# A change to a kernel

A Trainium2 kernel in raw Bass. Each change is traced through the code before it is run; then its result is given, and at the end why.

## The inputs

From the reference program:

~~~python
kernel_name = 'mk_xattn_ffn_d1_seqx_r4_0f6ec2'
~~~

The reference program's inputs, by name, type and shape:

~~~text
x: float32 [16, 256, 256]
ctx_1024: float32 [16, 256, 256]
L0_ffn_w_gate: float32 [704, 256]
L0_ffn_w_up: float32 [704, 256]
L0_ffn_w_down: float32 [256, 704]
~~~

## The kernel

This version passes the check below. Parts that the changes do not touch are left out, as marked.

~~~python
import concourse.bass as bass
from concourse import mybir
from contextlib import ExitStack
fp32 = mybir.dt.float32
bf16 = mybir.dt.bfloat16
int32 = mybir.dt.int32
ALU = mybir.AluOpType
ACT = mybir.ActivationFunctionType
AX = mybir.AxisListType
B, S, D = 16, 256, 256
H, DK = 16, 16
QT = S // 128
FI = 704
BLK = 16
TILES = B * QT
NT = 6
FH = FI // 2
HG = 4
NG = H // HG
EPS = 1e-5
PROD = 6 * DK
MAGIC, ONE, UP, TINY = 2.0 ** 22, 1 + 2.0 ** -21, 1 + 2.0 ** -23, 1e-12
WCOLS = 3 * NT * D
WS = WCOLS // B
LOTS = 8 + NT
ROWS = PROD + 2
RING = 4
CONSTS = 8
AHEAD = 24
LEAD = 3
class Step:
    def __init__(self, first, count, period, i=None):
        self.first, self.count, self.period, self.i = first, count, period, i
    def item(self, off):
        t = self.first + off
        return t if self.i is None else self.i * self.period + t
    def times(self, off, per, more=0):
        t = max(per * (self.first + off) + more, 0)
        return t if self.i is None else self.i * (self.period * per) + t
    def turn(self, off, ring, per=1):
        t = per * ((self.first + off) // ring + 1)
        return t if self.i is None else self.i * (self.period // ring * per) + t
    def slot(self, off, ring):
        return (self.first + off) % ring
    def has(self, off):
        return 0 <= self.first + off < self.count
def steps(eng, body, begin, start, turns, period, end, count):
    for t in range(begin, start):
        body(Step(t, count, period))
    with eng.Fori(0, turns) as i:
        for c in range(period):
            body(Step(start + c, count, period, i))
    for t in range(start + turns * period, end):
        body(Step(t, count, period))
def attention_steps(eng, body, start=1):
    steps(eng, body, -LEAD, start, (B - LEAD - 1) // RING, RING, B - 1, B)
def ffn_steps(eng, body):
    steps(eng, body, 0, 5, (TILES - 8) // 2, 2, TILES + 3, TILES)
def program(nc, x, ctx_in, wg_in, wu_in, wd_in, out):
    x_d = x.rearrange("b (q p) c -> p (b q) c", p=128)
    c_d = ctx_in.rearrange("b (q p) c -> p (b q) c", p=128)
    o_d = out.rearrange("b (q p) c -> p (b q) c", p=128)
    es = ExitStack()
    with es:
        def sb(name, shape, dt=fp32):
            return es.enter_context(nc.sbuf_tensor(name, shape, dt))
        def pb(name, shape, dt=fp32):
            return es.enter_context(nc.psum_tensor(name, shape, dt))
        def sem(name):
            return es.enter_context(nc.semaphore(name))
        X1 = sb("X1", [128, TILES * D])
        W = sb("W", [128, WCOLS])
        WN = [W[:, m * NT * D:(m + 1) * NT * D].rearrange("p (r c) -> p r c", c=D) for m in range(2)]
        WD = W[:, 2 * NT * D:].rearrange("p (r c) -> p r c", r=2)
        WC = sb("WC", [128, WS])
# ... lines 76 to 78 left out
        below = sb("below", [128, 1])
        mhalf, ones = sb("mhalf", [128, QT]), sb("ones", [128, (ROWS - PROD) * H * S // 128], bf16)
        C = [sb(f"C{r}", [128, QT, D]) for r in range(RING)]
        QN = sb("QN", [128, QT, 2, DK, H // 2])
        REST = sb("REST", [128, QT, 2, DK, H // 2])
        KB = [sb(f"KB{r}", [128, 3, QT, 2, DK, H // 2], bf16) for r in range(2)]
        QB = [sb(f"QB{r}", [128, 3, QT, 2, DK, H // 2], bf16) for r in range(2)]
        KP = [sb(f"KP{r}", [128, 3, 512], bf16) for r in range(2)]
        QP = [sb(f"QP{r}", [128, 3, 512], bf16) for r in range(2)]
        KS = [sb(f"KS{r}", [128, H, S], bf16) for r in range(RING)]
        QS = [sb(f"QS{r}", [128, H, S], bf16) for r in range(RING)]
        VA = [sb(f"VA{r}", [128, QT, H, 32]) for r in range(2)]
        P = [sb(f"P{r}", [128, HG, QT, S]) for r in range(2)]
        OT = [sb(f"OT{r}", [128, NG, S]) for r in range(2)]
        stats = sb("stats", [128, QT, 6])
        mv = sb("mv", [128, QT, 2])
        ve = [sb(f"ve{r}", [128, QT]) for r in range(2)]
        rstd = [sb(f"rstd{r}", [128, QT]) for r in range(2)]
        MF = [sb(f"MF{r}", [128, QT, H]) for r in range(2)]
        MP = [sb(f"MP{r}", [128, QT, 2, H], bf16) for r in range(2)]
        MT = [sb(f"MT{r}", [2 * H, S], bf16) for r in range(2)]
        rden = sb("rden", [128, H])
        onrm = [sb(f"onrm{q}", [128, H, DK]) for q in range(QT)]
        fstats, fmv = sb("fstats", [128, 6]), [sb(f"fmv{r}", [128, 2]) for r in range(2)]
        fve = [sb(f"fve{r}", [128, 1]) for r in range(2)]
        frstd = [sb(f"frstd{r}", [128, 1]) for r in range(2)]
        xmax, xscale, xinv = ([sb(f"{n}{r}", [128, D // BLK]) for r in range(2)] for n in ("xmax", "xscale", "xinv"))
        hmax, hscale, hinv = ([sb(f"{n}{r}", [128, FI // BLK]) for r in range(2)] for n in ("hmax", "hscale", "hinv"))
        def carve(stack, *widths):
            words, at, carved = stack[:, :, :].rearrange("p h t -> p (h t)").bitcast(fp32), 0, []
            for w in widths:
                carved.append(words[:, at:at + w])
                at += w
            return carved
        WTR = [carve(z, 2 * FI)[0].rearrange("p (k c) -> p k c", k=2) for z in (KS[0], QS[0])]
        WDT = carve(KS[1], NT * D)[0].rearrange("p (k c) -> p k c", c=D)
        XN0, XN1, XC0, XC1, XQ0, XQ1, XT0, XT1 = carve(QS[1], *[D] * 8)
        XN = [XN0, XN1]
        XC = [XC0, XC1]
        XQ = [XQ0, XQ1]
        XT = [z.rearrange("p (k c) -> p k c", k=2) for z in (XT0, XT1)]
        (HN0, HC0, SG0), (HN1, HC1, SG1) = (carve(z, FI, FI, FH) for z in (KS[2], QS[2]))
        HN = [HN0, HN1]
        HC = [HC0, HC1]
        SG = [SG0, SG1]
        (HQ0, HQ1, OB0), (HT0, HT1, OB1) = (carve(z, NT * 128, NT * 128, D) for z in (KS[3], QS[3]))
        HQ = [HQ0, HQ1]
        HT = [z.rearrange("p (k c) -> p k c", k=NT) for z in (HT0, HT1)]
        OB = [OB0, OB1]
        SC = [pb(f"SC{r}", [128, QT, S]) for r in range(3)]
        MX = [pb(f"MX{r}", [128, QT, S]) for r in range(2)]
        PV = pb("PV", [128, 2, S])
        T = pb("T", [128, 2, 512])
        TA, TB = T[:, 0, :], T[:, 1, :]
        TA16, TB16 = TA.bitcast(bf16), TB.bitcast(bf16)
        GP = [MX[0][:, :, :].rearrange("p q s -> p (q s)")[:, 0:FH], SC[0][:, :, :].rearrange("p q s -> p (q s)")[:, 0:FH]]
        UPP = [PV[:, :, :].rearrange("p q s -> p (q s)")[:, 0:FH], SC[1][:, :, :].rearrange("p q s -> p (q s)")[:, 0:FH]]
        DP = SC[2][:, 0, :]
        XP = MX[1][:, 0, :].rearrange("p (k c) -> p k c", k=2)
        HP = T[:, :, :].rearrange("p a (b c) -> p (a b) c", c=128)[:, 0:NT, :]
        loaded = [sem(f"loaded{r}") for r in range(RING)]
        stacked = [sem(f"stacked{r}") for r in range(RING)]
        m_stacked = [sem(f"m_stacked{r}") for r in range(2)]
        consts = sem("consts")
        ve_ready, rstd_ready, qn_ready = sem("ve_ready"), sem("rstd_ready"), sem("qn_ready")
        stats_seq, parts_seq = sem("stats_seq"), sem("parts_seq")
        k_tr, q_tr, m_tr, o_tr = sem("k_tr"), sem("q_tr"), sem("m_tr"), sem("o_tr")
        k_parts, q_parts = sem("k_parts"), sem("q_parts")
        k_out, q_out = sem("k_out"), sem("q_out")
        v_ready = sem("v_ready")
        mx_ready, mx_done = sem("mx_ready"), sem("mx_done")
        m_hi, m_parts, mt_ready = sem("m_hi"), sem("m_parts"), sem("mt_ready")
        sc_ready, exp_done = sem("sc_ready"), sem("exp_done")
        pv_done, pv_out = sem("pv_done"), sem("pv_out")
        o_den, o_norm, x1_ready = sem("o_den"), sem("o_norm"), sem("x1_ready")
        w_zeroed, w_loaded = sem("w_zeroed"), sem("w_loaded")
        w_seq, w_scaled, w_abs, w_c, w_grid, w_done = (sem(n) for n in
            ("w_seq", "w_scaled", "w_abs", "w_c", "w_grid", "w_done"))
        ones_ready, ones_out = sem("ones_ready"), sem("ones_out")
        w_tr, w_out = sem("w_tr"), sem("w_out")
        zeroed = sem("zeroed")
        h_abs, x_abs = sem("h_abs"), sem("x_abs")
        f_seq, fve_ready, frstd_ready = sem("f_seq"), sem("fve_ready"), sem("frstd_ready")
        x_seq, xc_ready, x_pool, xq_ready = sem("x_seq"), sem("xc_ready"), sem("x_pool"), sem("xq_ready")
        xp_ready, xt_ready, gu_ready, silu_done, h_done = (sem(n) for n in
            ("xp_ready", "xt_ready", "gu_ready", "silu_done", "h_done"))
        h_seq, hc_ready, h_pool, hq_ready = sem("h_seq"), sem("hc_ready"), sem("h_pool"), sem("hq_ready")
        hp_ready, ht_ready, down_ready, out_ready = (sem(n) for n in ("hp_ready", "ht_ready", "down_ready", "out_ready"))
        stored = [sem(f"stored{r}") for r in range(2)]
        passed = sem("passed")
        block = es.enter_context(nc.Block())
        def tiles(b):
            return bass.ds(b * (QT * D), QT * D)
        def gate(eng):
            eng.sem_inc(passed, 1)
        def by_parity(cols):
            return cols.rearrange("p (a e d) -> p e d a", e=2, d=DK)
        def tile(t):
            return X1[:, bass.ds(t * D, D)]
        def blocks(z):
            return z.rearrange("p (b k) -> p b k", k=BLK)
        def each(z):
            return z.unsqueeze(2).to_broadcast([128, z.shape[1], BLK])
        lots = []
        for m in range(2):
            for k in range(2):
                for a in range(2):
                    rs = range(3 * a, 3 * a + 3)
                    lots.append((WTR[m][:, k, 384 * a:min(FI, 384 * a + 384)],
                                 [WN[m][0:min(128, FI - 128 * r), r, 128 * k:128 * (k + 1)] for r in rs]))
        for c in range(NT):
            lots.append((WDT[:, c, :], [WD[:, r, 128 * c:128 * (c + 1)] for r in range(2)]))
        def w_bank(n):
            return MX[n % 2][:, :, :].rearrange("p q s -> p (q s)")
        def wslice(st, off):
            return W[:, bass.ds(st.item(off) * WS, WS)]
        @block.sync
        def _(sp):
            def load(b, r):
                sp.dma_start(X1[:, tiles(b)].rearrange("p (q c) -> p q c", q=QT),
                             x_d[:, bass.ds(b * QT, QT), :]).then_inc(loaded[r], 16)
                sp.dma_start(C[r][:, :, :], c_d[:, bass.ds(b * QT, QT), :]).then_inc(loaded[r], 16)
            def stack(dst, parts, order, r):
                for j, p in enumerate(order):
                    sp.dma_start(dst[DK * j:DK * (j + 1), :, :].rearrange("d h t -> d (h t)"),
                                 parts[:, p, :]).then_inc(stacked[r], 16)
# ... lines 205 to 218 left out
            def attention_step(st):
                if st.first >= 0 and st.has(RING):
                    sp.wait_ge(v_ready, st.times(0, 1, 1))
                    gate(sp)
                    load(st.item(RING), st.slot(RING, RING))
                if st.has(LEAD):
                    r = st.slot(LEAD, RING)
                    sp.wait_ge(k_out, st.times(LEAD, 3, 3))
                    gate(sp)
                    sp.wait_ge(sc_ready, st.times(0, H, 1))
                    gate(sp)
                    stack(KS[r], KP[st.slot(LEAD, 2)], (0, 1, 2, 0, 1, 0), r)
                if st.has(1):
                    sp.wait_ge(mt_ready, st.times(1, 1, 1))
                    gate(sp)
                    r = st.slot(1, 2)
                    sp.dma_start(QS[st.slot(1, RING)][PROD:ROWS, :, :].rearrange("d h t -> d (h t)"),
                                 MT[r][:, :]).then_inc(m_stacked[r], 16)
                if st.has(LEAD):
                    sp.wait_ge(q_out, st.times(LEAD, 3, 3))
                    gate(sp)
                    stack(QS[r_q(st)], QP[st.slot(LEAD, 2)], (0, 0, 0, 1, 1, 2), r_q(st))
            def r_q(st):
                return st.slot(LEAD, RING)
            def ffn_step(st):
                if st.has(-3):
                    r = st.slot(-3, 2)
                    sp.wait_ge(out_ready, st.times(-3, 1, 1))
                    gate(sp)
                    sp.dma_start(o_d[:, bass.ds(st.item(-3), 1), :].rearrange("p a c -> p (a c)"),
                                 OB[r][:, :]).then_inc(stored[r], 16)
            attention_steps(sp, attention_step, start=0)
            for t in (-3, -2):
                ffn_step(Step(t, TILES, 2))
            attention_step(Step(B - 1, B, RING))
            ffn_step(Step(-1, TILES, 2))
            attention_step(Step(B, B, RING))
            ffn_steps(sp, ffn_step)
            for r in range(2):
                sp.wait_ge(stored[r], 16 * (TILES // 2))
        @block.gpsimd
        def _(pool):
            nc.gpsimd.memset(WN[0][64:128, NT - 1, :], 0.0).then_inc(w_zeroed, 1)
            nc.gpsimd.memset(WN[1][64:128, NT - 1, :], 0.0).then_inc(w_zeroed, 1)
            pool.wait_ge(w_zeroed, 2)
            for r in range(2):
                nc.gpsimd.memset(WD[:, r, FI:], 0.0).then_inc(w_zeroed, 1)
            pool.wait_ge(w_zeroed, 4)
            nc.gpsimd.memset(ident[:, :], 0.0).then_inc(consts, 1)
            nc.gpsimd.memset(identb[:, :], 0.0).then_inc(consts, 1)
            pool.wait_ge(consts, 2)
            for m in (ident, identb):
                nc.gpsimd.affine_select(out=m[:, :], in_=m[:, :], compare_op=ALU.not_equal, fill=1.0,
                                        base=0, pattern=[[-1, 128]], channel_multiplier=1).then_inc(consts, 1)
            nc.gpsimd.memset(below[:, :], -MAGIC * ONE).then_inc(consts, 1)
            nc.gpsimd.memset(mhalf[:, :], -0.5).then_inc(consts, 1)
            for r, first in enumerate((sc_ready, o_tr)):
                nc.gpsimd.memset(VA[r][:, :, :, DK:DK + 1], 1.0).then_inc(first, 1)
            pool.wait_ge(sc_ready, 1)
            pool.wait_ge(o_tr, 1)
            for r in range(2):
                nc.gpsimd.memset(VA[r][:, :, :, DK + 1:32], 0.0).then_inc(consts, 1)
            pool.wait_ge(consts, CONSTS)
            def split(source, parts, seq, done, st):
                for q in range(QT):
                    nc.gpsimd.tensor_scalar(parts[:, 0, q, :, :, :], source(q), 1.0, 0.0,
                                            ALU.mult, ALU.add).then_inc(parts_seq, 1)
                pool.wait_ge(parts_seq, st.times(LEAD, 10, seq + 2))
                for q in range(QT):
                    nc.gpsimd.tensor_tensor(REST[:, q, :, :, :], source(q), parts[:, 0, q, :, :, :],
                                            ALU.subtract).then_inc(parts_seq, 1)
                rest = REST[:, :, :, :, :].rearrange("p q e d a -> p (q e d a)")
                second, third = (parts[:, n, :, :, :, :].rearrange("p q e d a -> p (q e d a)") for n in (1, 2))
                pool.wait_ge(parts_seq, st.times(LEAD, 10, seq + 4))
                gate(pool)
                nc.gpsimd.tensor_scalar(second, rest, 1.0, 0.0, ALU.mult, ALU.add).then_inc(parts_seq, 1)
                pool.wait_ge(parts_seq, st.times(LEAD, 10, seq + 5))
                nc.gpsimd.tensor_tensor(third, rest, second, ALU.subtract).then_inc(done, 1)
            def attention_step(st):
                if st.has(LEAD):
                    r, rc = st.slot(LEAD, 2), st.slot(LEAD, RING)
                    pool.wait_ge(loaded[rc], st.turn(LEAD, RING, 32))
                    pool.wait_ge(k_tr, st.times(LEAD - 2, 2, 2))
                    pool.wait_ge(q_parts, st.times(LEAD, 1))
                    gate(pool)
                    split(lambda q: by_parity(C[rc][:, q, :]), KB[r], 0, k_parts, st)
                    pool.wait_ge(ve_ready, st.times(LEAD, 1, 1))
                    nc.gpsimd.tensor_tensor(rstd[r][:, :], ve[r][:, :], mhalf[:, :], ALU.pow).then_inc(rstd_ready, 1)
                if st.has(1):
                    r, rc = st.slot(1, 2), st.slot(1, RING)
                    pool.wait_ge(loaded[rc], st.turn(1, RING, 32))
                    pool.wait_ge(pv_done, st.times(0, NG))
                    gate(pool)
                    nc.gpsimd.tensor_scalar(VA[r][:, :, :, 0:DK],
                                            C[rc][:, :, :].rearrange("p q (h d) -> p q h d", d=DK),
                                            1.0, 0.0, ALU.mult, ALU.add).then_inc(v_ready, 1)
                if st.has(LEAD):
                    r = st.slot(LEAD, 2)
                    pool.wait_ge(qn_ready, st.times(LEAD, QT, QT))
                    pool.wait_ge(q_tr, st.times(LEAD - 2, 2, 2))
                    pool.wait_ge(k_parts, st.times(LEAD, 1, 1))
                    gate(pool)
                    split(lambda q: QN[:, q, :, :, :], QB[r], 5, q_parts, st)
                if st.has(LEAD - 1):
                    ws = wslice(st, LEAD - 1)
                    pool.wait_ge(w_c, st.times(LEAD - 1, 1, 1))
                    gate(pool)
                    nc.gpsimd.tensor_tensor(ws, ws, WC[:, :], ALU.add).then_inc(w_grid, 1)
                    pool.wait_ge(w_grid, st.times(LEAD - 1, 2, 1))
                    gate(pool)
                    nc.gpsimd.tensor_tensor(ws, ws, WC[:, :], ALU.subtract).then_inc(w_grid, 1)
                    pool.wait_ge(w_grid, st.times(LEAD - 1, 2, 2))
                    gate(pool)
                    nc.gpsimd.tensor_tensor(blocks(ws), blocks(ws), each(wscale[st.slot(LEAD - 1, 2)][:, :]),
                                            ALU.mult).then_inc(w_done, 1)
                if st.has(LEAD):
                    ws = wslice(st, LEAD)
                    pool.wait_ge(w_seq, st.times(LEAD, 4, 4))
                    gate(pool)
                    nc.gpsimd.tensor_tensor(blocks(ws), blocks(ws), each(winv[:, :]), ALU.mult).then_inc(w_scaled, 1)
                if st.has(-1):
                    for q in range(QT):
                        xt = X1[:, bass.ds(st.item(-1) * (QT * D) + q * D, D)]
                        pool.wait_ge(o_norm, st.times(-1, QT, q + 1))
                        nc.gpsimd.tensor_tensor(xt, xt, onrm[q][:, :, :].rearrange("p h d -> p (h d)"),
                                                ALU.add).then_inc(x1_ready, 1)
            def grid(z, c, sem_, wait_sem, st, off):
                pool.wait_ge(wait_sem, st.times(off, 1, 1))
                nc.gpsimd.tensor_tensor(z, z, c, ALU.add).then_inc(sem_, 1)
                pool.wait_ge(sem_, st.times(off, 2, 1))
                nc.gpsimd.tensor_tensor(z, z, c, ALU.subtract).then_inc(sem_, 1)
            def ffn_step(st):
                if st.has(-1) and st.first < TILES:
                    r = st.slot(-1, 2)
                    grid(HN[r][:, :], HC[r][:, :], h_pool, hc_ready, st, -1)
                if st.has(2):
                    r = st.slot(2, 2)
                    grid(XN[r][:, :], XC[r][:, :], x_pool, xc_ready, st, 2)
                    pool.wait_ge(x_pool, st.times(2, 2, 2))
                    pool.wait_ge(xp_ready, st.times(1, 1))
                    nc.gpsimd.tensor_tensor(blocks(XQ[r][:, :]), blocks(XN[r][:, :]), each(xscale[r][:, :]),
                                            ALU.mult).then_inc(xq_ready, 1)
                if st.has(3):
                    r = st.slot(3, 2)
                    pool.wait_ge(fve_ready, st.times(3, 1, 1))
                    nc.gpsimd.tensor_tensor(frstd[r][:, :], fve[r][:, :], mhalf[:, 0:1], ALU.pow).then_inc(frstd_ready, 1)
            attention_steps(pool, attention_step)
            for t in (-3, -2):
                ffn_step(Step(t, TILES, 2))
            attention_step(Step(B - 1, B, RING))
            ffn_step(Step(-1, TILES, 2))
            attention_step(Step(B, B, RING))
            pool.wait_ge(sc_ready, B * H + 1)
            for r in range(2):
                nc.gpsimd.memset(HQ[r][:, FI:], 0.0).then_inc(zeroed, 1)
            ffn_steps(pool, ffn_step)
        @block.scalar
        def _(act):
            def part_out(parts, n, tr, out_sem, st):
                rs = st.slot(LEAD - 2, RING)
                act.wait_ge(tr, st.times(LEAD, 2, 1 + n // 2))
                if n == 0 and st.first + LEAD >= 2:
                    act.wait_ge(stacked[rs], st.turn(LEAD - 2, RING, 192))
                nc.scalar.activation(parts[:, n, :], (TA16[:, 0:512], TA16[:, 512:], TB16[:, 0:512])[n],
                                     ACT.Copy).then_inc(out_sem, 1)
            def exp(st, g, j):
                if not st.has(0):
                    return
                h = HG * g + j
                act.wait_ge(sc_ready, st.times(0, H, h + 2))
                if j == 0:
                    act.wait_ge(pv_done, st.times(0, NG, g - 1))
                nc.scalar.activation(P[g % 2][:, j, :, :], SC[h % 3][:, :, :], ACT.Exp,
                                     scale=0.25).then_inc(exp_done, 1)
            def evacuate(st, off, half):
                r = st.slot(off, 2)
                act.wait_ge(pv_done, st.times(off, NG, 2 * half + 2))
                if half == 0:
                    act.wait_ge(o_tr, st.times(off - 1, 2, 1))
                nc.scalar.activation(OT[r][:, 2 * half:2 * half + 2, :], PV[:, :, :], ACT.Copy).then_inc(pv_out, 1)
            def attention_step(st):
                for g in range(NG):
                    for j in range(HG):
                        exp(st, g, j)
                        if (g, j) == (0, 1) and st.has(LEAD - 1):
                            act.wait_ge(w_scaled, st.times(LEAD - 1, 1, 1))
                            act.wait_ge(w_grid, st.times(LEAD - 1, 2))
                            nc.scalar.activation(WC[:, :], wslice(st, LEAD - 1), ACT.Abs, scale=MAGIC).then_inc(w_abs, 1)
                        if (g, j) == (1, 0) and st.has(LEAD):
                            part_out(KP[st.slot(LEAD, 2)], 0, k_tr, k_out, st)
                        if (g, j) == (1, 2) and st.has(LEAD):
                            part_out(KP[st.slot(LEAD, 2)], 1, k_tr, k_out, st)
                        if (g, j) == (1, 0) and st.has(LEAD):
                            part_out(KP[st.slot(LEAD, 2)], 2, k_tr, k_out, st)
                        if (g, j) == (0, 2) and st.has(-1):
                            evacuate(st, -1, 1)
                        if (g, j) == (2, 3) and st.has(0):
                            evacuate(st, 0, 0)
                        if (g, j) == (3, 1) and st.has(LEAD):
                            part_out(QP[st.slot(LEAD, 2)], 0, q_tr, q_out, st)
                        if (g, j) == (3, 3) and st.has(LEAD):
                            part_out(QP[st.slot(LEAD, 2)], 1, q_tr, q_out, st)
                        if (g, j) == (3, 3) and st.has(LEAD):
                            part_out(QP[st.slot(LEAD, 2)], 2, q_tr, q_out, st)
            def silu(st, a):
                act.wait_ge(gu_ready, st.times(0, 4, 2 * a + 1))
                act.wait_ge(h_done, st.times(-1, 2, a + 1))
                nc.scalar.activation(SG[a][:, :], GP[a], ACT.Silu).then_inc(silu_done, 1)
            def ffn_step(st):
                if st.has(0):
                    silu(st, 0)
                if st.has(-1) and st.first < TILES:
                    r = st.slot(-1, 2)
                    act.wait_ge(h_abs, st.times(-1, 2, 1))
                    nc.scalar.activation(HC[r][:, :], HC[r][:, :], ACT.Relu, bias=below[:, :]).then_inc(h_abs, 1)
                    act.wait_ge(h_abs, st.times(-1, 2, 2))
                    nc.scalar.activation(HC[r][:, :], HC[r][:, :], ACT.Copy, bias=MAGIC * ONE).then_inc(hc_ready, 1)
                if st.has(-2):
                    r = st.slot(-2, 2)
                    act.wait_ge(hp_ready, st.times(-2, 1, 1))
                    act.wait_ge(down_ready, st.times(-3, 1))
                    nc.scalar.activation(HT[r][:, :, :], HP, ACT.Copy).then_inc(ht_ready, 1)
                if st.has(1):
                    r = st.slot(1, 2)
                    act.wait_ge(xp_ready, st.times(1, 1, 1))
                    act.wait_ge(gu_ready, st.times(0, 4))
                    nc.scalar.activation(XT[r][:, :, :], XP, ACT.Copy).then_inc(xt_ready, 1)
                if st.has(2):
                    r = st.slot(2, 2)
                    act.wait_ge(x_seq, st.times(2, 6, 6))
                    nc.scalar.activation(XC[r][:, :], XN[r][:, :], ACT.Abs, scale=MAGIC).then_inc(x_abs, 1)
                if st.has(0):
                    silu(st, 1)
                    r = st.slot(0, 2)
                    act.wait_ge(h_seq, st.times(0, 5, 5))
                    nc.scalar.activation(HC[r][:, :], HN[r][:, :], ACT.Abs, scale=MAGIC).then_inc(h_abs, 1)
            attention_steps(act, attention_step)
            for t in (-3, -2):
                ffn_step(Step(t, TILES, 2))
            attention_step(Step(B - 1, B, RING))
            attention_step(Step(B, B, RING))
            ffn_step(Step(-1, TILES, 2))
            ffn_steps(act, ffn_step)
        @block.vector
        def _(dve):
            nc.vector.memset(ones[:, :], 1.0).then_inc(ones_ready, 1)
            def maximum(st, g, j):
                off, h = divmod(HG * g + j + AHEAD, H)
                if not st.has(off):
                    return
                dve.wait_ge(mx_ready, st.times(off, H, h + 1))
                nc.vector.tensor_reduce(MF[st.slot(off, 2)][:, :, h:h + 1], MX[h % 2][:, :, :], AX.X, ALU.max,
                                        negate=True).then_inc(mx_done, 1)
            def statistics(st):
                b, rc = st.item(LEAD), st.slot(LEAD, RING)
                dve.wait_ge(loaded[rc], st.turn(LEAD, RING, 32))
                for q in range(QT):
                    nc.vector.bn_stats(stats[:, q, :], X1[:, bass.ds(b * (QT * D) + q * D, D)]).then_inc(stats_seq, 1)
            def aggregate(st):
                for q in range(QT):
                    dve.wait_ge(stats_seq, st.times(LEAD, 4, 2))
                    gate(dve)
                    nc.vector.bn_aggr(mv[:, q, :], stats[:, q, :]).then_inc(stats_seq, 1)
            def variance(st):
                dve.wait_ge(stats_seq, st.times(LEAD, 4, 4))
                nc.vector.tensor_scalar(ve[st.slot(LEAD, 2)][:, :], mv[:, :, 1], EPS, None, ALU.add).then_inc(ve_ready, 1)
            def normalise(st, q):
                r, b = st.slot(LEAD, 2), st.item(LEAD)
                dve.wait_ge(rstd_ready, st.times(LEAD, 1, 1))
                dve.wait_ge(q_parts, st.times(LEAD, 1))
                nc.vector.tensor_scalar(QN[:, q, :, :, :],
                                        by_parity(X1[:, bass.ds(b * (QT * D) + q * D, D)]),
                                        mv[:, q, 0:1], rstd[r][:, q:q + 1],
                                        ALU.subtract, ALU.mult).then_inc(qn_ready, 1)
            def maxima_high(st):
                r = st.slot(1, 2)
                dve.wait_ge(mx_done, st.times(1, H, H))
                nc.vector.tensor_copy(MP[r][:, :, 0, :], MF[r][:, :, :]).then_inc(m_hi, 1)
            def maxima_low(st):
                r = st.slot(1, 2)
                dve.wait_ge(m_hi, st.times(1, 1, 1))
                nc.vector.tensor_tensor(MP[r][:, :, 1, :], MF[r][:, :, :], MP[r][:, :, 0, :],
                                        ALU.subtract).then_inc(m_parts, 1)
            def maxima_out(st):
                r = st.slot(1, 2)
                dve.wait_ge(m_tr, st.times(1, 1, 1))
                if st.first + 1 >= 2:
                    dve.wait_ge(m_stacked[r], st.turn(-1, 2, 16))
                nc.vector.tensor_copy(MT[r][:, :], TB16[0:2 * H, 0:S]).then_inc(mt_ready, 1)
            heads = TA.rearrange("p (h c) -> p h c", c=32)
            def denominators(st, q):
                dve.wait_ge(o_tr, st.times(-1, 2, q + 2))
                nc.vector.reciprocal(rden[:, :], heads[:, :, DK]).then_inc(o_den, 1)
            def output(st, q):
                dve.wait_ge(x1_ready, st.times(-2, QT, q + 1))
                dve.wait_ge(o_den, st.times(-1, 2, q + 1))
                nc.vector.tensor_tensor(onrm[q][:, :, :], heads[:, :, 0:DK],
                                        rden[:, :].unsqueeze(2).to_broadcast([128, H, DK]),
                                        ALU.mult).then_inc(o_norm, 1)
            def limits(amax, scale, inv, sem_, per, first, st, off):
                dve.wait_ge(sem_, st.times(off, per, first))
                nc.vector.tensor_scalar(scale, amax, 1 / 6, TINY, ALU.mult, ALU.max).then_inc(sem_, 1)
                nc.vector.tensor_scalar(inv, amax, UP / 6, TINY * UP, ALU.mult, ALU.max).then_inc(sem_, 1)
            def invert(inv, sem_, per, first, st, off):
                dve.wait_ge(sem_, st.times(off, per, first + 2))
                nc.vector.reciprocal(inv, inv).then_inc(sem_, 1)
            def scales(amax, scale, inv, sem_, per, first, st, off):
                limits(amax, scale, inv, sem_, per, first, st, off)
                invert(inv, sem_, per, first, st, off)
                dve.wait_ge(sem_, st.times(off, per, first + 3))
            def weight_maxima(st):
                if st.first == -LEAD:
                    dve.wait_ge(w_loaded, 80)
                dve.wait_ge(w_scaled, st.times(LEAD, 1))
                nc.vector.tensor_reduce(wmax[:, :], blocks(wslice(st, LEAD)), AX.X, ALU.max,
                                        apply_absolute_value=True).then_inc(w_seq, 1)
            def weight_limits(st):
                limits(wmax[:, :], wscale[st.slot(LEAD, 2)][:, :], winv[:, :], w_seq, 4, 1, st, LEAD)
            def weight_inverses(st):
                invert(winv[:, :], w_seq, 4, 1, st, LEAD)
            def round_weights(st):
                dve.wait_ge(w_abs, st.times(LEAD - 1, 1, 1))
                nc.vector.tensor_scalar(WC[:, :], WC[:, :], MAGIC * ONE, None, ALU.max).then_inc(w_c, 1)
            def weights_out(n):
                dve.wait_ge(w_tr, n + 1)
                dst = lots[n][0]
                nc.vector.tensor_copy(dst, w_bank(n)[:, 0:dst.shape[1]]).then_inc(w_out, 1)
            def attention_step(st):
                for g in range(NG):
                    for j in range(HG):
                        maximum(st, g, j)
                        if (g, j) == (0, 1) and st.has(LEAD):
                            statistics(st)
                        if (g, j) == (0, 1) and st.has(LEAD):
                            aggregate(st)
                        if (g, j) == (0, 2) and st.has(LEAD):
                            variance(st)
                        if (g, j) == (1, 1) and st.has(LEAD):
                            weight_maxima(st)
                        if (g, j) == (1, 2) and st.has(LEAD):
                            weight_limits(st)
                        if (g, j) == (2, 3) and st.has(LEAD):
                            weight_inverses(st)
                        if (g, j) == (1, 0) and st.has(LEAD):
                            normalise(st, 0)
                        if (g, j) == (1, 0) and st.has(LEAD):
                            normalise(st, 1)
                        if (g, j) == (2, 0) and st.has(1):
                            maxima_high(st)
                        if (g, j) == (2, 0) and st.has(1):
                            maxima_low(st)
                        if (g, j) == (2, 0) and st.has(-1):
                            denominators(st, 0)
                        if (g, j) == (2, 1) and st.has(-1):
                            output(st, 0)
                        if (g, j) == (2, 2) and st.has(1):
                            maxima_out(st)
                        if (g, j) == (2, 2) and st.has(-1):
                            denominators(st, 1)
                        if (g, j) == (2, 2) and st.has(-1):
                            output(st, 1)
                        if (g, j) == (1, 3) and st.has(LEAD - 1):
                            round_weights(st)
                        if st.first == B - 1 and HG * g + j < LOTS:
                            weights_out(HG * g + j)
            def inner(st, a):
                dve.wait_ge(gu_ready, st.times(0, 4, 2 * a + 2))
                dve.wait_ge(silu_done, st.times(0, 2, a + 1))
                dve.wait_ge(hq_ready, st.times(-1, 1))
                nc.vector.tensor_tensor(HN[st.slot(0, 2)][:, a * FH:(a + 1) * FH], UPP[a], SG[a][:, :],
                                        ALU.mult).then_inc(h_done, 1)
            def result(st):
                r = st.slot(-3, 2)
                dve.wait_ge(down_ready, st.times(-3, 1, 1))
                if st.first - 3 >= 2:
                    dve.wait_ge(stored[r], st.turn(-5, 2, 16))
                nc.vector.tensor_tensor(OB[r][:, :], DP, tile(st.item(-3)), ALU.add).then_inc(out_ready, 1)
            def ffn_step(st):
                r, rs = st.slot(2, 2), st.slot(3, 2)
                if st.has(2):
                    dve.wait_ge(frstd_ready, st.times(2, 1, 1))
                    dve.wait_ge(xq_ready, st.times(1, 1))
                    nc.vector.tensor_scalar(XN[r][:, :], tile(st.item(2)), fmv[r][:, 0:1], frstd[r][:, 0:1],
                                            ALU.subtract, ALU.mult).then_inc(x_seq, 1)
                if st.has(-3):
                    result(st)
                if st.has(2):
                    dve.wait_ge(x_seq, st.times(2, 6, 1))
                    nc.vector.tensor_reduce(xmax[r][:, :], blocks(XN[r][:, :]), AX.X, ALU.max,
                                            apply_absolute_value=True).then_inc(x_seq, 1)
                if st.has(3):
                    dve.wait_ge(x1_ready, st.times(3, 1, 1))
                    gate(dve)
                    nc.vector.bn_stats(fstats[:, :], tile(st.item(3))).then_inc(f_seq, 1)
                if st.has(2):
                    limits(xmax[r][:, :], xscale[r][:, :], xinv[r][:, :], x_seq, 6, 2, st, 2)
                if st.has(0):
                    inner(st, 0)
                if st.has(3):
                    dve.wait_ge(f_seq, st.times(3, 2, 1))
                    gate(dve)
                    nc.vector.bn_aggr(fmv[rs][:, :], fstats[:, :]).then_inc(f_seq, 1)
                if st.has(2):
                    invert(xinv[r][:, :], x_seq, 6, 2, st, 2)
                if st.has(3):
                    dve.wait_ge(f_seq, st.times(3, 2, 2))
                    nc.vector.tensor_scalar(fve[rs][:, :], fmv[rs][:, 1:2], EPS, None, ALU.add).then_inc(fve_ready, 1)
                if st.has(2):
                    dve.wait_ge(x_seq, st.times(2, 6, 5))
                    nc.vector.tensor_tensor(blocks(XN[r][:, :]), blocks(XN[r][:, :]), each(xinv[r][:, :]),
                                            ALU.mult).then_inc(x_seq, 1)
                if st.has(0):
                    inner(st, 1)
                if st.has(2):
                    dve.wait_ge(x_abs, st.times(2, 1, 1))
                    nc.vector.tensor_scalar(XC[r][:, :], XC[r][:, :], MAGIC * ONE, None, ALU.max).then_inc(xc_ready, 1)
                if st.has(0):
                    r = st.slot(0, 2)
                    dve.wait_ge(h_done, st.times(0, 2, 2))
                    nc.vector.tensor_reduce(hmax[r][:, :], blocks(HN[r][:, :]), AX.X, ALU.max,
                                            apply_absolute_value=True).then_inc(h_seq, 1)
                    scales(hmax[r][:, :], hscale[r][:, :], hinv[r][:, :], h_seq, 5, 1, st, 0)
                    nc.vector.tensor_tensor(blocks(HN[r][:, :]), blocks(HN[r][:, :]), each(hinv[r][:, :]),
                                            ALU.mult).then_inc(h_seq, 1)
                if st.first == TILES:
                    r = st.slot(-1, 2)
                    dve.wait_ge(h_abs, st.times(-1, 2, 1))
                    nc.vector.tensor_scalar(HC[r][:, :], HC[r][:, :], MAGIC * ONE, None, ALU.max).then_inc(hc_ready, 1)
                    dve.wait_ge(hc_ready, st.times(-1, 1, 1))
                    nc.vector.tensor_tensor(HN[r][:, :], HN[r][:, :], HC[r][:, :], ALU.add).then_inc(h_pool, 1)
                    dve.wait_ge(h_pool, st.times(-1, 2, 1))
                    nc.vector.tensor_tensor(HN[r][:, :], HN[r][:, :], HC[r][:, :], ALU.subtract).then_inc(h_pool, 1)
                if st.has(-1):
# ... lines 652 to 654 left out
                    nc.vector.tensor_tensor(blocks(HQ[r][:, 0:FI]), blocks(HN[r][:, :]), each(hscale[r][:, :]),
                                            ALU.mult).then_inc(hq_ready, 1)
            attention_steps(dve, attention_step)
            for t in (-3, -2):
                ffn_step(Step(t, TILES, 2))
            attention_step(Step(B - 1, B, RING))
            ffn_step(Step(-1, TILES, 2))
            attention_step(Step(B, B, RING))
            ffn_steps(dve, ffn_step)
        @block.tensor
        def _(pe):
            def transpose_part(src, n, bank):
                for e in range(2):
                    for q in range(QT):
                        at = 512 * (n % 2) + e * S + q * 128
                        last = nc.tensor.transpose(bank[:, at:at + 128],
                                                   src[:, n, q, e, :, :].rearrange("p d a -> p (d a)"),
                                                   identb[:, :])
                return last
            def keys(st, bank):
                src = KB[st.slot(LEAD, 2)]
                if bank == 0:
                    pe.wait_ge(k_parts, st.times(LEAD, 1, 1))
                    pe.wait_ge(q_out, st.times(LEAD, 3))
                    transpose_part(src, 0, TA16)
                    transpose_part(src, 1, TA16).then_inc(k_tr, 1)
                else:
                    pe.wait_ge(q_out, st.times(LEAD, 3))
                    transpose_part(src, 2, TB16).then_inc(k_tr, 1)
# ... lines 684 to 695 left out
            def maxima(st):
                pe.wait_ge(m_parts, st.times(1, 1, 1))
                if st.has(LEAD):
                    pe.wait_ge(k_out, st.times(LEAD, 3, 3))
                else:
                    pe.wait_ge(q_out, 3 * B)
                    pe.wait_ge(mt_ready, st.times(1, 1))
                for q in range(QT):
                    last = nc.tensor.transpose(TB16[0:2 * H, q * 128:(q + 1) * 128],
                                               MP[st.slot(1, 2)][:, q, :, :].rearrange("p a h -> p (a h)"), identb[:, :])
                last.then_inc(m_tr, 1)
# ... lines 707 to 717 left out
            def scores(st, g, j):
# ... lines 719 to 721 left out
                if h == 0:
                    pe.wait_ge(m_stacked[st.slot(0, 2)], st.turn(0, 2, 16))
                pe.wait_ge(exp_done, st.times(0, H, h - 2 if h > 2 else (0, -2, -1)[h]))
                for k in range(QT):
# ... lines 726 to 728 left out
            def max_scores(st, g, j):
# ... lines 730 to 733 left out
                if h == 0:
                    pe.wait_ge(stacked[r], st.turn(off, RING, 192))
                pe.wait_ge(mx_done, st.times(off, H, h - 1))
                for q in range(QT):
# ... lines 738 to 756 left out
            def transpose_weights(n):
                if n == 0:
                    pe.wait_ge(w_done, B)
                    pe.wait_ge(mx_done, B * H)
                if n >= 2:
                    pe.wait_ge(w_out, n - 1)
                for j, src in enumerate(lots[n][1]):
                    rows = src.shape[0]
                    last = nc.tensor.transpose(w_bank(n)[:, 128 * j:128 * j + rows], src, ident[0:rows, 0:rows])
                last.then_inc(w_tr, 1)
            def attention_step(st):
                for g in range(NG):
                    for j in range(HG):
                        scores(st, g, j)
                        max_scores(st, g, j)
                        if (g, j) == (1, 1) and st.has(LEAD):
                            keys(st, 0)
                        if (g, j) == (1, 1) and st.has(LEAD):
                            keys(st, 1)
                        if (g, j) == (2, 0) and st.has(-1):
                            outputs(st, 0)
                        if (g, j) == (2, 2) and st.has(1):
                            maxima(st)
                        if (g, j) == (2, 3) and st.has(-1):
                            outputs(st, 1)
                        if (g, j) == (3, 0) and st.has(LEAD):
                            queries(st, 0)
                        if (g, j) == (3, 2) and st.has(LEAD):
                            queries(st, 1)
                        if st.first == B - 1 and HG * g + j < LOTS:
                            transpose_weights(HG * g + j)
                        if j == 1:
                            values(st, g, 0)
                        if j == 3:
                            values(st, g, 1)
            def inner(st, a, m):
                if m == 0:
                    if a == 0:
                        pe.wait_ge(xt_ready, st.times(0, 1, 1))
                    pe.wait_ge(h_done, st.times(-1, 2, a + 1))
                for k in range(2):
                    last = nc.tensor.matmul((GP, UPP)[m][a], XT[st.slot(0, 2)][:, k, :],
                                            WTR[m][:, k, a * FH:(a + 1) * FH], start=(k == 0), stop=(k == 1))
                last.then_inc(gu_ready, 1)
            def ffn_step(st):
                if st.has(0):
                    inner(st, 0, 0)
                    inner(st, 0, 1)
                if st.has(1):
                    r = st.slot(1, 2)
                    pe.wait_ge(xq_ready, st.times(1, 1, 1))
                    pe.wait_ge(xt_ready, st.times(0, 1, 1))
                    for k in range(2):
                        last = nc.tensor.transpose(XP[:, k, :], XQ[r][:, 128 * k:128 * (k + 1)], ident[:, :])
                    last.then_inc(xp_ready, 1)
                if st.has(0):
                    inner(st, 1, 0)
                if st.has(-2):
                    r = st.slot(-2, 2)
                    pe.wait_ge(hq_ready, st.times(-2, 1, 1))
                    if st.first == 2:
                        pe.wait_ge(zeroed, 2)
                    pe.wait_ge(ht_ready, st.times(-2, 1))
                    for c in range(NT):
                        last = nc.tensor.transpose(HP[:, c, :], HQ[r][:, 128 * c:128 * (c + 1)], ident[:, :])
                    last.then_inc(hp_ready, 1)
                if st.has(0):
                    inner(st, 1, 1)
                if st.has(-2):
                    r = st.slot(-2, 2)
                    pe.wait_ge(ht_ready, st.times(-2, 1, 1))
                    pe.wait_ge(out_ready, st.times(-2, 1))
                    for c in range(NT):
                        last = nc.tensor.matmul(DP, HT[r][:, c, :], WDT[:, c, :], start=(c == 0), stop=(c == NT - 1))
                    last.then_inc(down_ready, 1)
# ... lines 832 to 841 left out
_INS = ["x", "ctx_1024", "L0_ffn_w_gate", "L0_ffn_w_up", "L0_ffn_w_down"]
def kernel(**inputs):
# ... lines 844 to 848 left out
    for name in _INS:
        a = np.ascontiguousarray(inputs[name])
        arrays[f"in_{name}"] = a
        args.append(nc.dram_tensor(f"in_{name}", a.shape, mybir.dt.from_np(a.dtype), kind="ExternalInput").ap())
    args.append(nc.dram_tensor("out_0", (B, S, D), fp32, kind="ExternalOutput").ap())
# ... lines 854 to 857 left out
~~~

## The check

Each version is built for the chip and then run in the instruction-level simulator with its race detector on. The run must end, and the outputs must be finite and agree with the reference within bounds. A version can fail by a data race, a semaphore race, a deadlock, NaN or inf, wrong values, a read of memory that it has not written, or a refusal by the build. The simulator fills memory that was never written with NaN and refuses most reads of bytes that still belong to an earlier tile.

## Change 1, to the kernel above

~~~diff
--- before.py
+++ after.py
@@ -52,8 +52,8 @@
             body(Step(start + c, count, period, i))
     for t in range(start + turns * period, end):
         body(Step(t, count, period))
-def attention_steps(eng, body, start=1):
-    steps(eng, body, -LEAD, start, (B - LEAD - 1) // RING, RING, B - 1, B)
+def attention_steps(eng, body, start=2):
+    steps(eng, body, -LEAD, start, (B - LEAD - start) // RING, RING, B - 1, B)
 def ffn_steps(eng, body):
     steps(eng, body, 0, 5, (TILES - 8) // 2, 2, TILES + 3, TILES)
 def program(nc, x, ctx_in, wg_in, wu_in, wd_in, out):
@@ -99,9 +99,9 @@
         MT = [sb(f"MT{r}", [2 * H, S], bf16) for r in range(2)]
         rden = sb("rden", [128, H])
         onrm = [sb(f"onrm{q}", [128, H, DK]) for q in range(QT)]
-        fstats, fmv = sb("fstats", [128, 6]), [sb(f"fmv{r}", [128, 2]) for r in range(2)]
-        fve = [sb(f"fve{r}", [128, 1]) for r in range(2)]
-        frstd = [sb(f"frstd{r}", [128, 1]) for r in range(2)]
+        fstats, fve = sb("fstats", [128, QT, 6]), [sb(f"fve{r}", [128, QT]) for r in range(2)]
+        fmv = sb("fmv", [128, QT, 2])
+        fmean, frstd = sb("fmean", [128, TILES]), sb("frstd", [128, TILES])
         xmax, xscale, xinv = ([sb(f"{n}{r}", [128, D // BLK]) for r in range(2)] for n in ("xmax", "xscale", "xinv"))
         hmax, hscale, hinv = ([sb(f"{n}{r}", [128, FI // BLK]) for r in range(2)] for n in ("hmax", "hscale", "hinv"))
         def carve(stack, *widths):
@@ -159,6 +159,7 @@
         zeroed = sem("zeroed")
         h_abs, x_abs = sem("h_abs"), sem("x_abs")
         f_seq, fve_ready, frstd_ready = sem("f_seq"), sem("fve_ready"), sem("frstd_ready")
+        fmean_ready = sem("fmean_ready")
         x_seq, xc_ready, x_pool, xq_ready = sem("x_seq"), sem("xc_ready"), sem("x_pool"), sem("xq_ready")
         xp_ready, xt_ready, gu_ready, silu_done, h_done = (sem(n) for n in
             ("xp_ready", "xt_ready", "gu_ready", "silu_done", "h_done"))
@@ -294,6 +295,11 @@
                 nc.gpsimd.tensor_scalar(second, rest, 1.0, 0.0, ALU.mult, ALU.add).then_inc(parts_seq, 1)
                 pool.wait_ge(parts_seq, st.times(LEAD, 10, seq + 5))
                 nc.gpsimd.tensor_tensor(third, rest, second, ALU.subtract).then_inc(done, 1)
+            def root_of_variance(st):
+                pool.wait_ge(fve_ready, st.times(-2, 1, 1))
+                gate(pool)
+                nc.gpsimd.tensor_tensor(frstd[:, bass.ds(st.item(-2) * QT, QT)], fve[st.slot(-2, 2)][:, :],
+                                        mhalf[:, :], ALU.pow).then_inc(frstd_ready, 1)
             def attention_step(st):
                 if st.has(LEAD):
                     r, rc = st.slot(LEAD, 2), st.slot(LEAD, RING)
@@ -336,6 +342,8 @@
                     pool.wait_ge(w_seq, st.times(LEAD, 4, 4))
                     gate(pool)
                     nc.gpsimd.tensor_tensor(blocks(ws), blocks(ws), each(winv[:, :]), ALU.mult).then_inc(w_scaled, 1)
+                if st.has(-2):
+                    root_of_variance(st)
                 if st.has(-1):
                     for q in range(QT):
                         xt = X1[:, bass.ds(st.item(-1) * (QT * D) + q * D, D)]
@@ -358,10 +366,8 @@
                     pool.wait_ge(xp_ready, st.times(1, 1))
                     nc.gpsimd.tensor_tensor(blocks(XQ[r][:, :]), blocks(XN[r][:, :]), each(xscale[r][:, :]),
                                             ALU.mult).then_inc(xq_ready, 1)
-                if st.has(3):
-                    r = st.slot(3, 2)
-                    pool.wait_ge(fve_ready, st.times(3, 1, 1))
-                    nc.gpsimd.tensor_tensor(frstd[r][:, :], fve[r][:, :], mhalf[:, 0:1], ALU.pow).then_inc(frstd_ready, 1)
+                if st.first == 1:
+                    root_of_variance(Step(B + 1, B, RING))
             attention_steps(pool, attention_step)
             for t in (-3, -2):
                 ffn_step(Step(t, TILES, 2))
@@ -543,6 +549,21 @@
                 dve.wait_ge(w_tr, n + 1)
                 dst = lots[n][0]
                 nc.vector.tensor_copy(dst, w_bank(n)[:, 0:dst.shape[1]]).then_inc(w_out, 1)
+            def result_statistics(st):
+                b = st.item(-2)
+                dve.wait_ge(x1_ready, st.times(-2, QT, QT))
+                for q in range(QT):
+                    gate(dve)
+                    nc.vector.bn_stats(fstats[:, q, :], X1[:, bass.ds(b * (QT * D) + q * D, D)]).then_inc(f_seq, 1)
+            def result_variance(st):
+                b = st.item(-2)
+                dve.wait_ge(f_seq, st.times(-2, 4, 2))
+                for q in range(QT):
+                    gate(dve)
+                    nc.vector.bn_aggr(fmv[:, q, :], fstats[:, q, :]).then_inc(f_seq, 1)
+                dve.wait_ge(f_seq, st.times(-2, 4, 4))
+                nc.vector.tensor_scalar(fve[st.slot(-2, 2)][:, :], fmv[:, :, 1], EPS, None, ALU.add).then_inc(fve_ready, 1)
+                nc.vector.tensor_copy(fmean[:, bass.ds(b * QT, QT)], fmv[:, :, 0]).then_inc(fmean_ready, 1)
             def attention_step(st):
                 for g in range(NG):
                     for j in range(HG):
@@ -577,6 +598,10 @@
                             denominators(st, 1)
                         if (g, j) == (2, 2) and st.has(-1):
                             output(st, 1)
+                        if (g, j) == (3, 0) and st.has(-2):
+                            result_statistics(st)
+                        if (g, j) == (3, 1) and st.has(-2):
+                            result_variance(st)
                         if (g, j) == (1, 3) and st.has(LEAD - 1):
                             round_weights(st)
                         if st.first == B - 1 and HG * g + j < LOTS:
@@ -594,11 +619,18 @@
                     dve.wait_ge(stored[r], st.turn(-5, 2, 16))
                 nc.vector.tensor_tensor(OB[r][:, :], DP, tile(st.item(-3)), ALU.add).then_inc(out_ready, 1)
             def ffn_step(st):
-                r, rs = st.slot(2, 2), st.slot(3, 2)
+                r = st.slot(2, 2)
+                if st.first == 1:
+                    result_statistics(Step(B + 1, B, RING))
+                    result_variance(Step(B + 1, B, RING))
                 if st.has(2):
-                    dve.wait_ge(frstd_ready, st.times(2, 1, 1))
+                    dve.wait_ge(frstd_ready, st.turn(2, 2))
+                    dve.wait_ge(fmean_ready, st.turn(2, 2))
                     dve.wait_ge(xq_ready, st.times(1, 1))
-                    nc.vector.tensor_scalar(XN[r][:, :], tile(st.item(2)), fmv[r][:, 0:1], frstd[r][:, 0:1],
+                    t = st.item(2)
+                    nc.vector.tensor_scalar(XN[r][:, :], tile(t),
+                                            fmean[:, bass.ds(t, 1)],
+                                            frstd[:, bass.ds(t, 1)],
                                             ALU.subtract, ALU.mult).then_inc(x_seq, 1)
                 if st.has(-3):
                     result(st)
@@ -606,23 +638,12 @@
                     dve.wait_ge(x_seq, st.times(2, 6, 1))
                     nc.vector.tensor_reduce(xmax[r][:, :], blocks(XN[r][:, :]), AX.X, ALU.max,
                                             apply_absolute_value=True).then_inc(x_seq, 1)
-                if st.has(3):
-                    dve.wait_ge(x1_ready, st.times(3, 1, 1))
-                    gate(dve)
-                    nc.vector.bn_stats(fstats[:, :], tile(st.item(3))).then_inc(f_seq, 1)
                 if st.has(2):
                     limits(xmax[r][:, :], xscale[r][:, :], xinv[r][:, :], x_seq, 6, 2, st, 2)
                 if st.has(0):
                     inner(st, 0)
-                if st.has(3):
-                    dve.wait_ge(f_seq, st.times(3, 2, 1))
-                    gate(dve)
-                    nc.vector.bn_aggr(fmv[rs][:, :], fstats[:, :]).then_inc(f_seq, 1)
                 if st.has(2):
                     invert(xinv[r][:, :], x_seq, 6, 2, st, 2)
-                if st.has(3):
-                    dve.wait_ge(f_seq, st.times(3, 2, 2))
-                    nc.vector.tensor_scalar(fve[rs][:, :], fmv[rs][:, 1:2], EPS, None, ALU.add).then_inc(fve_ready, 1)
                 if st.has(2):
                     dve.wait_ge(x_seq, st.times(2, 6, 5))
                     nc.vector.tensor_tensor(blocks(XN[r][:, :]), blocks(XN[r][:, :]), each(xinv[r][:, :]),
~~~

### Trace

1. The hunks, in order.
   - `attention_steps`: default `start` 1 becomes 2, turns become `(B - LEAD - start) // RING`.
   - Buffers: `fstats` becomes [128, 2, 6], `fve{r}` [128, 2], `fmv` one [128, 2, 2]; `fmean` and `frstd` become [128, 32].
   - New semaphore `fmean_ready`.
   - Pool: new `root_of_variance`, called in `attention_step` under `has(-2)` and in `ffn_step` at `st.first == 1`; the per-tile pow goes.
   - Vector: `result_statistics` at (3, 0), `result_variance` at (3, 1), both again at ffn step 1; the per-tile `bn_stats`, `bn_aggr` and `fve` go; the `XN` operands become `fmean` and `frstd` columns at `bass.ds(t, 1)`.

2. Loop ranges. Default engines: prologue -3..1, turns (16-3-2)//4 = 2 covering 2..9, then 10..14 unrolled, then 15 and 16 by hand. Sync with `start=0`: (16-3-0)//4 = 3, covering 0..11, then 12..14, as before. Inside the loop `first` is 2..5 and `has` tests only `first`. At the largest real step, 9, `LEAD` reaches batch 12, below 16. `has(-2)` is true for `first` 2..5, batches 0..7. With start 1 the first body copy would have had `first - 2 = -1` and skipped a batch each turn; starting at 2 removes that. Slots mod 4 and mod 2 stay fixed since the period is 4. The tensor engine's own call is in a left-out region.

3. Coverage of batches. Steps 2..16 handle `item(-2)` = 0..14. Batch 15 comes from `Step(B + 1, B, RING)`, `item(-2)` = 15, slot 1. Is ffn step 1 executed exactly once? `ffn_steps` unrolls 0..4, and its loop has `first` 5 and 6, so yes, with an integer index.

4. Semaphore counts.
   - `f_seq`: two `bn_stats` and two `bn_aggr` per batch. The waits `times(-2, 4, 2)` and `times(-2, 4, 4)` are 2 and 4 at b=0, 30 and 32 at b=7, 62 and 64 at b=15. All increments are on Vector.
   - `fve_ready`, `frstd_ready`, `fmean_ready`: one per batch.
   - The reader waits `st.turn(2, 2)`: tile 0 gives 1, tile 1 gives 1, tile 2 gives 2. In the ffn loop, `first` 5 gives 7//2+1 = 4 plus i for tile 7+2i; `first` 6 gives 5+i for tile 8+2i. Tiles 30 and 31 need 16. Each count has one producing engine, so no alternative increment can meet a wait.

5. Does the new Pool wait close a cycle? In Pool step s, `root_of_variance` waits for `fve_ready` of batch s-2, made by Vector at (3, 1) of step s. Vector at (3, 0) waits for `x1_ready` of batch s-2, made in Pool step s-1. Vector's `output` calls in step s, at (2, 1) and (2, 2), need that same batch.
   - What follows the root in Pool step s is `x1` of batch s-1, needed by Vector only in step s+1. The other Pool outputs of step s (`k_parts`, `rstd_ready`, `v_ready`, `q_parts`, `w_grid`, `w_done`, `w_scaled`) precede the root in Pool's order. The maxima at (3, 1) belong to batch s+2, whose splits were made in Pool step s-1. No printed cycle.

6. The tail. Vector ffn step 1 waits `x1_ready >= 32`; Pool's step 16 makes that value before its `ffn_steps`. Pool reaches the root at the end of ffn step 1, after the tile-3 grid; that grid needs `xc_ready` for tile 3, whose `XN` needs only `frstd_ready >= 2`. Batch 15's `frstd` is needed first at tile 30, ffn step 28. Vector's ffn step -2 needs batch 0's values, made in step 2. No hang appears.

7. Overwrites.
   - `fstats`: the second `f_seq` wait proves both `bn_aggr` reads done before the next batch.
   - `fmv`: is the `tensor_copy` to `fmean` finished when the next `bn_aggr` writes `fmv`? The next `bn_aggr` waits on `f_seq` of `bn_stats` instructions queued after that copy, and the Trainium skill's PSUM page gives VectorE a strict FIFO queue; the page on VectorE adds that a next op does not start until the pipe empties unless it is not held. The intervening semaphore wait on a later Vector instruction separates the two.
   - `fve[r]`: the Vector write for batch b+2 happens in step b+4 after `x1_ready` for b+2. Pool issues that add in step b+3, after the pow of batch b; each Pool core finishes its share of one instruction before the next. The read is over.
   - `fmean` and `frstd` have a column per tile, written once. Pool's write of columns 30 and 31 never meets a Vector read of earlier columns.

8. Reads after writes. `bn_aggr` waits for both stats; the `fve` op and the copy wait for both aggregates. The pow waits `fve_ready`; `XN` waits for both columns. The removed `x1_ready` wait guarded `tile(t)`: `result_statistics` already waited `times(-2, QT, QT)` on Vector, 2 at b=0 and 32 at b=15, so all 32 tiles are covered before `XN`.

9. Shapes and operands. Pow: `frstd` slice [128, 2], `fve` [128, 2], `mhalf` [128, 2]. `fmv[:, :, 1]` and `fmv[:, :, 0]` are [128, 2], the form `mv[:, :, 1]` takes. Everything added lies in SBUF, so Pool touches no PSUM. Growth is a few hundred bytes per partition, so no sum is needed.

10. Are `fmean[:, bass.ds(t, 1)]` and `frstd[:, bass.ds(t, 1)]` legal? In ffn steps -2..4 and 29 `t` is an integer. In the loop it is a register expression, and these are pointer scalars, where the old ones had fixed addresses. Both are fp32, so the Trainium skill's rule in the page on VectorE that two [P, 1] scalars share a dtype is met, and each is one value per partition. Whether a scalar pointer may take a register-held address, the Trainium skill does not say. Tensor operands such as `tile(t)` already do. This stays the one open risk, a refusal if it fails.

11. Correction of scope for step 5: `scores`, `values`, `outputs`, `queries` and `max_scores` are partly left out, so the claim covers printed waits only; none of the diff touches those functions.

12. Weighing. Coverage, counts, ordering and tail all close. The numerics are the same `bn_stats`, `bn_aggr`, EPS and pow per tile. The riskiest new access is the `XN` read of `fmean` and `frstd` at a run-time column; its data is closed by `dve.wait_ge(frstd_ready, st.turn(2, 2))` and `dve.wait_ge(fmean_ready, st.turn(2, 2))`. Its encoding is the residual doubt. The forecast is a pass, with a build refusal as the runner-up.

Verdict before the run: it passes the check (chance of passing: 76 in 100).

### Result

The version passed the check. It also gave the right result on a Trainium2 chip.

## Why change 1 passed

A near version deadlocked:

~~~text
DeadlockException: Deadlock detected!
simulate(): machine quiescent with 14 timeline(s) still parked — deadlock:
  Core 0: DVE waits for an instruction of its own.
  The program has branches, so an instruction said to be still to come may never run.
  Core 0: DVE is stuck at I-2691 (EventSemaphore, just before kernel.py:561): f_seq (Sem152) is 14 and must be >= 18. DVE I-2669 (BNStats, kernel.py:555) adds 1 on each pass of its loop, and DVE is stuck in that loop at I-2691; 31 more instructions would add to it.
[cut]
~~~

From that version to this one (the hunks that bear on the fault; 4 others are left out):

~~~diff
--- before.py
+++ after.py
@@ -53,6 +53,6 @@
     for t in range(start + turns * period, end):
         body(Step(t, count, period))
-def attention_steps(eng, body, start=1):
-    steps(eng, body, -LEAD, start, (B - LEAD - 1) // RING, RING, B - 1, B)
+def attention_steps(eng, body, start=2):
+    steps(eng, body, -LEAD, start, (B - LEAD - start) // RING, RING, B - 1, B)
 def ffn_steps(eng, body):
     steps(eng, body, 0, 5, (TILES - 8) // 2, 2, TILES + 3, TILES)
~~~

`has` tests only `self.first + off`, so inside a rolled loop it gives the same answer on every turn. The new work runs at offset -2, so the first rolled body must have `first` of at least 2. `def attention_steps(eng, body, start=2)` secures that: (16-3-2)//4 = 2 turns cover steps 2 to 9, and the four copies together handle batches 0 to 7. Steps 10 to 16 add batches 8 to 14, and `Step(B + 1, B, RING)` adds batch 15.

The near version kept `start=1`: three turns, `first` 1 to 4. The copy with `first` 1 fails `has(-2)` at build time, so the new work is missing from that copy on every turn. Turn 0 rightly makes batches 0, 1, 2, so `f_seq` reaches 12. Turn 1 omits batch 3 at step 5. At step 6, batch 4, two `bn_stats` bring it to 14, while `st.times(-2, 4, 2)` asks 2 + 16 = 18. The message has exactly 14 and 18, with DVE waiting for its own later work.

The earlier kernel's deepest `has` offset in these loops was -1 in the printed code, for which `first` 1 suffices. The rule comes from the code, and the message confirms it. The four hunks left out are not needed to explain the deadlock.

The trace in hindsight. The forecast was right. Step 2 decided it, and steps 3 and 4 confirmed coverage and counts: 30 and 32 at b=7, 62 and 64 at b=15, 4 for tile 7, 16 for tiles 30 and 31 all recount. One false phrase is in step 2: start 1 would have "skipped a batch each turn". Of three turns, the first drops item -1, which is no batch; only batches 3 and 7 are lost. Step 10's doubt, run-time columns as scalar operands, is settled: the version built, passed and ran right on a chip. Step 5 rested partly on left-out lines of the tensor engine, as step 11 states; the pass settles that no deadlock arose.

To carry over. When a step function with a compile-time guard such as `has(off)` gains work at a more negative offset, check that the rolled loop's first index plus that offset is not below zero, and recompute the turn count with the new start.
